# A change to a kernel

A Trainium2 kernel in raw Bass. Each change is traced through the code before it is run; then its result is given, and at the end why.

## The inputs

From the reference program:

~~~python
kernel_name = 'mk_decoder_preln_d4_seqx_r8_30cd80'
~~~

The reference program's inputs, by name, type and shape:

~~~text
x: float32 [8, 128, 256]
ctx_2048: float32 [8, 128, 256]
mask_BxS2_if1: int32 [8, 128]
mask_BxS2_bk0: bool [8, 128]
L0_attn_Wu: float32 [256, 256]
L0_attn_bu: float32 [256]
L0_attn_Wv: float32 [256, 256]
L0_attn_bv: float32 [256]
L0_attn_Wg1: float32 [64, 256]
L0_attn_bg1: float32 [64]
L0_attn_Wg2: float32 [256, 64]
L0_attn_bg2: float32 [256]
L0_attn_conv_w: float32 [256, 1, 3]
L0_attn_conv_b: float32 [256]
L0_xattn_w: float32 [256]
L0_xattn_u: float32 [256]
L0_ffn_router_w: float32 [32, 256]
L0_ffn_gate_w: float32 [32, 96, 256]
L0_ffn_up_w: float32 [32, 96, 256]
L0_ffn_down_w: float32 [32, 256, 96]
L1_attn_Wq: float32 [256, 256]
L1_attn_Wk: float32 [256, 64]
L1_attn_Wv: float32 [256, 64]
L1_attn_Wo: float32 [256, 256]
L1_xattn_wq: float32 [256, 2048]
L1_xattn_wk: float32 [256, 512]
L1_xattn_wv: float32 [256, 512]
L1_xattn_wo: float32 [2048, 256]
L1_xattn_wk_ctx: float32 [256, 512]
L1_xattn_wv_ctx: float32 [256, 512]
L1_xattn_q_norm_w: float32 [128]
L1_xattn_k_norm_w: float32 [128]
L1_ffn_gate_w: float32 [256, 8]
L1_ffn_gate_b: float32 [8]
L1_ffn_expert_w: float32 [8, 256, 256]
L1_ffn_expert_b: float32 [8, 256]
L2_attn_W_in: float32 [256, 1288]
L2_attn_conv_w: float32 [768, 4]
L2_attn_conv_b: float32 [768]
L2_attn_dt_bias: float32 [8]
L2_attn_A_log: float32 [8]
L2_attn_D_param: float32 [8]
L2_attn_norm_w: float32 [512]
L2_attn_W_out: float32 [512, 256]
L2_xattn_w_q: float32 [256, 256]
L2_xattn_w_k: float32 [64, 256]
L2_xattn_w_v: float32 [64, 256]
L2_xattn_w_o: float32 [256, 256]
L2_xattn_b_o: float32 [256]
L2_ffn_w_gate: float32 [1024, 256]
L2_ffn_w_up: float32 [1024, 256]
L2_ffn_w_down: float32 [256, 1024]
L3_attn_in_proj_w: float32 [2112, 256]
L3_attn_conv1d_weight: float32 [1536, 1, 4]
L3_attn_conv1d_bias: float32 [1536]
L3_attn_z_bias: float32 [512]
L3_attn_D: float32 [64]
L3_attn_out_proj_w: float32 [256, 512]
L3_ffn_Wr: float32 [16, 256]
L3_ffn_br: float32 [16]
L3_ffn_W1: float32 [1024, 256]
L3_ffn_W2: float32 [256, 1024]
~~~

## The kernel

This version passes the check below. Parts that the changes do not touch are left out, as marked.

~~~python
from contextlib import ExitStack
import numpy as np
import concourse.bass as bass
from concourse import mybir
P = 128
NB = 8
D = 256
N = NB * P
G = 512
BANKS = 8
NEG = -1e30
LOW, IMM = -3.0e38, -3.3e38
# ... lines 13 to 34 left out
KV, XH = 4, 16
UNITS = NB * 8
ROUNDS = -(-UNITS // 3)
EXP_COLS = 640
QUADS = NE // 4
QUAD_COLS = sum(W_QUAD.values())
# ... lines 41 to 47 stand in the diff
ARENA_B = 12288
V_WINDOWS = sum(W_L1A.values())
def offsets(sizes):
    at, out = 0, {}
# ... lines 52 to 55 left out
def plans():
# ... lines 57 to 71 left out
        l += [("wt",)] if m == 0 else []
        l += [("wr", q, g) for q in range(QUADS) if m == max(0, 3 * q - 1) for g in range(2)]
    p["l0f"] = l
    first = [[("k", g), ("q", 0, g), ("q", 1, g)] for g in range(2)]
# ... lines 76 to 83 stand in the diff
            l += [("k", w)] if r == 0 else []
            l += [("k2", w)] if r == sums_of_keys_at(w) else []
            l += [("q", w, hh) for hh in queries_at(w, r)]
            l += [("rq", w)] if r == 2 else []
# ... lines 88 to 113 left out
    for what, b in quantised_order():
        if what == "in":
            l += [(k, b, h) for h in range(2) for k in ("gate", "up")]
        else:
            l += [(what, b)]
# ... lines 119 to 161 left out
    return range(3 * r, min(3 * r + 3, UNITS)) if r >= 0 else ()
def l0f_down(m):
    if m <= CHUNKS - 2:
        return [(m - 1, (0, 1, 2, 3))] if m else []
# ... lines 166 to 177 stand in the diff
    return hidden_order()[{6: slice(0, 2), 7: slice(2, 4)}.get(k, slice(k - 4, k - 3) if k >= 8 else slice(0, 0))]
def banks(plan):
    job_of, bank_of, use_of, uses, turn = {}, [], [], [0] * BANKS, 0
# ... lines 181 to 192 left out
def build(nc, a, out):
    plan = plans()
    job_of, bank_of, use_of = banks(plan)
    with ExitStack() as ctx:
# ... lines 197 to 204 left out
        XN = sb("XN", NB * D)
# ... lines 206 to 234 left out
        ctx_w_in, kc_in, vc_in = sem("ctx_w_in"), [sem(f"kc_in{i}") for i in range(2)], [sem(f"vc_in{g}") for g in range(2)]
        parked = [sem(f"parked{i}") for i in range(3)]
# ... lines 237 to 239 left out
        class Handoff:
            def __init__(self, name):
                self.sem, self.given, self.taken = sem(name), 0, 0
            def give(self):
                self.given += 1
                return 1
            def next(self):
                self.taken += 1
                return self.taken
        act_to_pe, dve_to_pe = Handoff("act_to_pe"), Handoff("dve_to_pe")
        act_to_dve, dve_to_act = Handoff("act_to_dve"), Handoff("dve_to_act")
        dve_to_pool, pool_to_dve, pool_own = Handoff("dve_to_pool"), Handoff("pool_to_dve"), sem("pool_own")
        tables_ready, queries_out = sem("tables_ready"), Handoff("queries_out")
# ... lines 253 to 264 stand in the diff
        def stepper(name):
            own, latest = Handoff(name), []
            def step(to=own):
                if isinstance(to, int):
                    latest[:] = [bank_free[bank_of[to]], use_of[to] + 1]
                else:
                    to.give()
                    latest[:] = [to.sem, to.given]
                return latest[0], 1
            return step, lambda: tuple(latest)
        dve_step, dve_last = stepper("dve_own")
# ... lines 276 to 283 left out
        MAGIC = float(3 << 22)
        def r3(ap, b):
            return ap.rearrange("p (a b) -> p a b", b=b)
        def xt(c, lo, hi, T=None):
            return (T or XT)[:, c * N + lo:c * N + hi]
        sm = lambda lo, n: small[:, lo:lo + n]
# ... lines 290 to 294 left out
        def wk(lo, n, p0=0, p1=P):
            return work[p0:p1, lo:lo + n]
        def wkb(lo, n, p0=0, p1=P):
            return work[p0:p1, lo:lo + n // 2].bitcast(BF16)
# ... lines 299 to 303 left out
        parts, parts_t, pick = wkb(16384, NB * 96), wkb(16896, N, 0, 96), wkb(17408, 1024, 0, 96)
# ... lines 305 to 348 left out
        def l3a_step(n):
            return XN[:, (n % 4) * G:(n % 4 + 1) * G] if n % 4 < 2 else wk(15360 + (n % 4 - 2) * G, G)
# ... lines 351 to 354 left out
        def l2f_normed(g):
            return C[:, 0:1024] if g == 0 else XN[:, 1024:2048]
        def l2f_whole(g):
            return C[:, 1024:1536].bitcast(BF16) if g == 0 else wkb(8704, 1024)
        def l2f_xt(g):
            return C[:, 1536:2048].bitcast(BF16) if g == 0 else wkb(9216, 1024)
# ... lines 361 to 364 left out
        from_half = XN[:, 1024:2048]
        def l1x_p(u):
            return wk(16384, 1024) if u % 2 == 0 else XN[:, 0:1024]
        def l1x_pt(u):
            return wk(17408, 1024) if u % 2 == 0 else XN[:, 1024:2048]
        def l1x_q(w, hh):
            return wk((w % 2) * 2048 + hh * G, G)
# ... lines 372 to 374 left out
            return r3(wk(8192 + (w % 2) * 1024, 1024), D)[:, :, kc * P:(kc + 1) * P]
        def l1x_v(g, i, kc):
            return wk((12288 + i * 1024 if g == 0 else 6144 + i * 1024 if i < 2 else 8192 + i * 1024) + kc * G, G)
# ... lines 378 to 384 stand in the diff
            J = lambda *k: job_of[k]
            last = lambda layer: job_of[(layer,) + plan[layer][-1]]
            def load(arena, name, s):
# ... lines 388 to 407 left out
            for n, (kind, b) in enumerate(parking()):
# ... lines 409 to 420 left out
            def context_keys(w):
# ... lines 422 to 424 left out
                sp.dma_start(l1x_k(w, 0), k_park[4 * g:4 * g + 4, :, kv * P:(kv + 1) * P].rearrange("b d t -> d b t")).then_inc(kc_in[w % 2], 16)
# ... lines 426 to 446 left out
        def _(pool):
            both = WA[:, V_WINDOWS:V_WINDOWS + 2072 + 56]
            pool_steps = [1]
            nc.gpsimd.memset(sm(112, 4), -0.5).then_inc(pool_own, 1)
            pool.wait_ge(pool_own, 1)
            nc.gpsimd.memset(head_power, -0.5).then_inc(pool_own, 1)
            pool.wait_ge(pool_own, 2)
            pool_steps[0] += 1
            def roots():
                for g in range(2):
                    pool.wait_ge(dve_to_pool.sem, dve_to_pool.next())
                    var = r3(sm(64 + 8 * g, 8), 2)[:, :, 1]
                    nc.gpsimd.tensor_scalar(sm(116 + 4 * g, 4), var, 1e-5, None, ALU.add).then_inc(pool_own, 1)
                    pool_steps[0] += 1
                    pool.wait_ge(pool_own, pool_steps[0])
                    nc.gpsimd.tensor_tensor(sm(88 + 4 * g, 4), sm(116 + 4 * g, 4), sm(112, 4), ALU.pow).then_inc(pool_to_dve.sem, pool_to_dve.give())
            roots()
            pool.wait_ge(ident_in, 16)
            pool.wait_ge(pool_to_dve.sem, pool_to_dve.given)
# ... lines 466 to 481 left out
            for b in range(NB):
                pool.wait_ge(key_squares.sem, key_squares.next())
                nc.gpsimd.tensor_scalar(sm(320 + 4 * b, 4), sm(288 + 4 * b, 4), 1.0 / P, 1e-6, ALU.mult, ALU.add).then_inc(pool_own, 1)
                pool_steps[0] += 1
                pool.wait_ge(pool_own, pool_steps[0])
                nc.gpsimd.tensor_tensor(sm(352 + 4 * b, 4), sm(320 + 4 * b, 4), sm(112, 4), ALU.pow).then_inc(key_roots.sem, key_roots.give())
# ... lines 488 to 495 left out
            for k, n in enumerate(("k", "ks")):
# ... lines 497 to 501 left out
            def turn(q, cos, sin):
# ... lines 503 to 505 left out
                nc.gpsimd.tensor_tensor(h(t, 0), h(q, 64), bc(sin, 64, 64), ALU.mult).then_inc(pool_own, 1)
                nc.gpsimd.tensor_tensor(h(t, 64), h(q, 0), bc(sin, 0, 64), ALU.mult).then_inc(pool_own, 1)
                pool_steps[0] += 2
                pool.wait_ge(pool_own, pool_steps[0])
                nc.gpsimd.tensor_tensor(q, q, bc(cos, 0, P), ALU.mult).then_inc(pool_own, 1)
                pool_steps[0] += 1
                pool.wait_ge(pool_own, pool_steps[0])
                nc.gpsimd.tensor_tensor(q, q, t, ALU.add).then_inc(pool_own, 1)
                pool_steps[0] += 1
                pool.wait_ge(pool_own, pool_steps[0])
            pool.wait_ge(wb_in, 16)
            pool.wait_ge(key_rooted.sem, key_rooted.next())
            for w in range(8):
                kk = l1x_k(w, 1)
                for what in ("k", 0, 1, 2, 3):
                    if not turned_by_dve(w, what):
                        pool.wait_ge(to_turn.sem, to_turn.next())
                        if what == "k":
# ... lines 524 to 533 stand in the diff
                nc.gpsimd.tensor_scalar(sm(768 + lo, 16), sm(768 + lo, 16), P * 1e-6, None, ALU.add).then_inc(pool_own, 1)
# ... lines 535 to 540 stand in the diff
            nc.gpsimd.memset(both, 0.0).then_inc(windows_zero, 1)
            pool.wait_ge(windows_zero, 2)
            nc.gpsimd.tensor_copy(tri_halves[0:64, :], cst("tri", 0, 64)[:, 0:64]).then_inc(halves_ready, 1)
            pool.wait_ge(halves_ready, 1)
            nc.gpsimd.tensor_copy(tri_halves[64:128, :], cst("tri", 64, 128)[:, 64:128]).then_inc(halves_ready, 1)
            pool.wait_ge(halves_ready, 2)
            for b in range(NB):
                pool.wait_ge(gate_squares.sem, gate_squares.next())
                nc.gpsimd.tensor_scalar(sm(144 + b, 1), sm(144 + b, 1), 1.0 / 512, 1e-5, ALU.mult, ALU.add).then_inc(pool_own, 1)
                pool_steps[0] += 1
                pool.wait_ge(pool_own, pool_steps[0])
                nc.gpsimd.tensor_tensor(sm(152 + b, 1), sm(144 + b, 1), sm(112, 1), ALU.pow).then_inc(gate_roots.sem, gate_roots.give())
# ... lines 553 to 555 left out
            for i, n in enumerate(("gate", "up", "down")):
                w = W(WB, W_L2F, n)
                for step in range(3):
                    if done:
                        pool.wait_ge(weights_ready, done)
                    if step == 0:
                        ins = nc.gpsimd.tensor_scalar(w, w, sm(139 + i, 1), MAGIC, ALU.mult, ALU.add)
                    elif step == 1:
                        ins = nc.gpsimd.tensor_scalar(w, w, MAGIC - 1.0, MAGIC + 1.0, ALU.max, ALU.min)
                    else:
                        ins = nc.gpsimd.tensor_scalar(wq[:, i * 2048:(i + 1) * 2048], w, MAGIC, None, ALU.subtract)
                    ins.then_inc(weights_ready, 1)
                    done += 1
            def next_step(ins):
                ins.then_inc(pool_own, 1)
                pool_steps[0] += 1
                pool.wait_ge(pool_own, pool_steps[0])
            for g in range(2):
                pool.wait_ge(dve_to_pool.sem, dve_to_pool.next())
                var, rstd, t = r3(sm(64 + 8 * g, 8), 2)[:, :, 1], sm(88 + 4 * g, 4), sm(116 + 4 * g, 4)
                next_step(nc.gpsimd.tensor_scalar(t, var, 1e-5, None, ALU.add))
                nc.gpsimd.tensor_tensor(rstd, t, sm(112, 4), ALU.pow).then_inc(pool_to_dve.sem, pool_to_dve.give())
                pool.wait_ge(pool_to_dve.sem, pool_to_dve.given)
                next_step(nc.gpsimd.tensor_tensor(t, var, rstd, ALU.mult))
                next_step(nc.gpsimd.tensor_tensor(t, t, rstd, ALU.mult))
                next_step(nc.gpsimd.tensor_scalar(t, t, 1e-6, None, ALU.add))
                nc.gpsimd.tensor_tensor(sm(152 + 4 * g, 4), t, sm(112, 4), ALU.pow).then_inc(rms_to_dve.sem, rms_to_dve.give())
            def hidden_rms(g):
                t = sm(116 + 4 * g, 4)
                pool.wait_ge(squares_to_pool.sem, 4 * g + 4)
                next_step(nc.gpsimd.tensor_scalar(t, sm(144 + 4 * g, 4), 1.0 / 1024, 1e-6, ALU.mult, ALU.add))
# ... lines 587 to 618 stand in the diff
                scale(b)
            roots()
            pool.wait_ge(halves_ready, 2)
            pool.wait_ge(steps_ready, 1)
# ... lines 623 to 629 left out
            for g in range(2):
# ... lines 631 to 635 left out
                for u in range(32):
# ... lines 637 to 640 left out
                    nc.gpsimd.tensor_tensor(r3(l3a_step(n), 64), steps.unsqueeze(2).to_broadcast([P, 8, 64]),
                                            tri_halves.unsqueeze(1).to_broadcast([P, 8, 64]), ALU.mult).then_inc(half_steps.sem, half_steps.give())
# ... lines 643 to 645 left out
        def _(pe):
# ... lines 647 to 668 left out
            def ln(layer, halves=(0, 1)):
                transposes(layer, "ln", XN, True, halves)
# ... lines 671 to 691 left out
            def quantised_transposes(layer, g):
                pe.wait_ge(whole_input.sem, whole_input.next())
                o = begin(layer, "qt", g).bitcast(BF16)
                for c in range(2):
                    for i in range(4):
                        ins = nc.tensor.transpose(o[:, c * G + i * P:c * G + (i + 1) * P], l2f_whole(g)[:, i * D + c * P:i * D + (c + 1) * P], identb[:, :])
                end(ins)
            def heads(layer, wo, pad):
                kbd = r3(wk(0, 8 * N), N)
                for key in heads_plan(SUMS_AT if layer == "l2x" else None):
# ... lines 702 to 709 left out
                    if key[0] == "s":
# ... lines 711 to 723 left out
                        for u, o in zip(units, os):
                            r, b, c = 32 * (u % 4), u // 8, u // 4 % 2
                            end(mm(r3(o, P), XN[r:r + 32, c * N + b * P:c * N + (b + 1) * P],
# ... lines 727 to 798 left out
            for b in range(NB + 2):
                if b < NB:
                    for i, n in enumerate(("kc", "vc")):
# ... lines 802 to 829 left out
            for m in range(CHUNKS + 1):
                if m < CHUNKS:
# ... lines 832 to 834 left out
                    for g in range(2):
                        for i, n in enumerate(("gate", "up")):
# ... lines 837 to 851 left out
                for x, pairs in l0f_down(m):
                    if pairs[0] == 0:
                        pe.wait_ge(dve_to_pe.sem, dve_to_pe.next())
                    for bp in pairs:
                        o = begin("l0f", "acc", bp) if x == 0 else bank(J("l0f", "acc", bp))
                        for i in range(2):
                            b = 2 * bp + i
                            ins = nc.tensor.matmul(o[:, i * D:(i + 1) * D], l0f_h(x)[:, b * P:(b + 1) * P],
                                                   quad(x // 3, "down")[:, x % 3 * D:(x % 3 + 1) * D],
                                                   start=x == 0 and i == 0, stop=x == CHUNKS - 1, skip_group_check=True)
# ... lines 862 to 891 left out
            exchanged_and_spread(1)
            pe.wait_ge(act_to_pe.sem, act_to_pe.next())
            heads("l1a", w1("o"), None)
# ... lines 895 to 912 stand in the diff
                    if kv == 0 and r == 0:
                        need_xt("l1x", g)
                    if r == 0:
# ... lines 916 to 921 left out
                    for hh in queries_at(w, r):
                        o = begin("l1x", "q", w, hh)
                        h = 4 * kv + hh
# ... lines 925 to 958 left out
                if 3 <= t:
# ... lines 960 to 962 left out
                    for hh in range(4):
                        h = 4 * (x // 4 % 4) + hh
                        ins = mm(o[:, 0:D], C[:, (x % 3) * G + hh * P:(x % 3) * G + (hh + 1) * P],
                                 wx("o", h * D, h * D + D), hh == 0, hh == 3)
# ... lines 967 to 1019 left out
            for b in range(NB + 4):
                if b < NB:
                    pe.wait_ge(decay_steps.sem, decay_steps.next())
                    for hh in range(2):
                        o = begin("l2a", "seg", b, hh)
                        end(mm(o, cst("strict"), XN[:, (b % 2) * 1024 + hh * G:(b % 2) * 1024 + (hh + 1) * G], True, True))
# ... lines 1026 to 1070 left out
            for what, b in quantised_order():
                if what == "qt":
                    quantised_transposes("l2f", 1)
                if what == "in":
                    g, t = b // 4, b % 4 * P
                    for h in range(2):
                        for i, n in enumerate(("gate", "up")):
                            o = begin("l2f", n, b, h)
                            for c in range(2):
                                pe.wait_ge(*freed(J("l2f" if g else "l2x", "qt", g)))
                                ins = mm(o, l2f_xt(g)[:, c * G + t:c * G + t + P],
# ... lines 1082 to 1088 stand in the diff
                        ins = nc.tensor.transpose(o[:, m * P:(m + 1) * P], wkb(14336, 8192)[:, b * 1024 + m * P:b * 1024 + (m + 1) * P],
                                                  identb[:, :])
                    end(ins)
                if what == "o":
# ... lines 1093 to 1109 left out
            for g in range(2):
# ... lines 1111 to 1132 left out
                more = lambda o, l, r, e: nc.tensor.matmul(o, l, r, start=False, stop=e, skip_group_check=True)
                for t in range(20):
# ... lines 1135 to 1149 left out
                    if t % 2 and 3 <= t < 19:
# ... lines 1151 to 1156 left out
                        for k in range(2):
                            skip = wk(i * G + (c2 + k) * P, P)
                            for o, lo in ((ya, 0), (yb, 64)):
                                nc.tensor.matmul(o[:, k * 64:(k + 1) * 64], skip, cst("ident")[:, lo:lo + 64],
                                                 start=k == 0, stop=False, skip_group_check=True)
# ... lines 1162 to 1228 left out
            for k in range(2, 16 + 4):
                if k < 16:
                    hidden_units(*hidden_order()[k])
                if k == 5:
                    o = begin("l3f", "mt").bitcast(BF16)
                    pe.wait_ge(dve_to_pe.sem, dve_to_pe.next())
                    for b in range(NB):
                        ins = nc.tensor.transpose(o[0:16, b * P:(b + 1) * P], wkb(8192, 128)[:, b * 16:(b + 1) * 16], identb[:, :])
                    end(ins)
                for m, g in masks_at(k):
                    o = begin("l3f", "m", m, g)
                    pe.wait_ge(*freed(J("l3f", "mt")))
                    end(mm(o, wkb(8768, 1024, 0, 16)[:, 2 * m * 64:(2 * m + 2) * 64], wkb(8256, 1024, 0, 16)[:, g * G:(g + 1) * G], True, True))
# ... lines 1242 to 1250 left out
        def _(act):
# ... lines 1252 to 1263 left out
            def normalise(g):
                act.wait_ge(dve_to_act.sem, dve_to_act.next())
                for b in (4 * g + 1, 4 * g + 3):
                    f(XN[:, b * D:(b + 1) * D], X[:, b * D:(b + 1) * D], ACT.Identity,
                      bias=sm(80 + b, 1), scale=sm(88 + b, 1)).then_inc(*act_step(act_to_pe))
# ... lines 1269 to 1274 left out
            for g in range(2):
                j = J("l0a", "h", g)
                act.wait_ge(*full(j))
                f(wk(g * G, G, 0, 64), bank(j, 64), ACT.Relu, bias=vec("bg1", 0, p1=64)).then_inc(*act_step(j))
            for rc in range(2):
                if rc == 1:
                    evac("l0a", "ctx", CT, (0, 1))
                for g in range(2):
                    j = J("l0a", "gate", rc, g)
                    act.wait_ge(*full(j))
                    f(wk(1024 + rc * N + g * G, G), bank(j), ACT.Sigmoid, bias=vec("bg2", rc)).then_inc(*act_step(act_to_dve))
                    act.wait_ge(*act_last())
                    act.sem_inc(bank_free[bank_of[j]], 1)
# ... lines 1288 to 1291 left out
            for c in range(2):
# ... lines 1293 to 1295 left out
                f(e, kp, ACT.Exp, bias=sm(134 + c, 1)).then_inc(*act_step(act_to_dve))
            evicted = [0]
            def evict_to(j, scale=None):
# ... lines 1299 to 1303 left out
                if scale is None:
                    f(ctx_out(n), bank(j), ACT.Copy).then_inc(*act_step(j))
                else:
                    f(ctx_out(n), bank(j), ACT.Copy, scale=scale).then_inc(*act_step(j))
                act.wait_ge(*act_last())
                act.sem_inc(to_park.sem, to_park.give())
            for b in range(NB + 2):
# ... lines 1311 to 1318 left out
                if 1 <= b <= NB:
# ... lines 1320 to 1322 left out
                    for kv in range(KV):
                        f(ctx_keys(x)[:, kv * P:(kv + 1) * P], bank(j)[:, kv * P:(kv + 1) * P], ACT.Copy,
                          scale=sm(352 + 4 * x + kv, 1)).then_inc(*act_step(*([scaled_keys] if kv == KV - 1 else [])))
                    act.wait_ge(*act_last())
                    act.sem_inc(bank_free[bank_of[j]], 1)
# ... lines 1328 to 1352 left out
            def values(layer):
# ... lines 1354 to 1360 left out
                act.sem_inc(bank_free[bank_of[j]], 1)
            def block_keys(layer, c, g, src, *to):
                for i in range(4):
                    f(wk((4 * c + i) * N + g * G, G), src, ACT.Copy, scale=cst("blk")[:, i:i + 1]).then_inc(*act_step(*(to if i == 3 else ())))
            def input_norm(g):
                act.wait_ge(input_roots.sem, input_roots.next())
                for i in range(4):
                    b = 4 * g + i
# ... lines 1369 to 1375 stand in the diff
                act.wait_ge(*full(j))
                f(l2f_xt(g), bank(j).bitcast(BF16), ACT.Copy).then_inc(*act_step(j))
            def heads(layer):
                for key in heads_plan(SUMS_AT if layer == "l2x" else None):
# ... lines 1380 to 1386 left out
                    if layer == "l2x" and key[0] == "s" and key[1] == QUANT_AT[3]:
                        input_whole(0)
# ... lines 1389 to 1395 left out
                    if key[0] == "s":
# ... lines 1397 to 1399 left out
                        for h in range(4):
                            f(wk(12288 + (u % 8) * G + h * P, P), bank(j)[:, h * P:(h + 1) * P], ACT.Exp,
                              bias=sm(704 + (u % 8) * 4 + h, 1)).then_inc(*act_step(*([j] if h == 3 else [])))
# ... lines 1403 to 1424 left out
            values("l1a")
            spread_keys(1)
            act.wait_ge(*act_last())
# ... lines 1428 to 1435 stand in the diff
                        act.wait_ge(dve_to_act.sem, dve_to_act.next())
                        if s_ == 0 and t >= 2:
                            act.wait_ge(*full(J("l1x", "t", t - 2, 1)))
# ... lines 1439 to 1445 stand in the diff
                if w < 8:
                    if r == 0:
                        j = J("l1x", "k", w)
# ... lines 1449 to 1454 left out
                        f(l1x_sq(0), bank(j), ACT.Square).then_inc(*act_step(act_to_dve if turned_by_dve(w, "k") else to_turn))
                        act.wait_ge(*act_last())
                        act.sem_inc(bank_free[bank_of[j]], 1)
# ... lines 1458 to 1463 stand in the diff
                    for hh in queries_at(w, r):
                        j = J("l1x", "q", w, hh)
                        act.wait_ge(*full(j))
                        if w >= 1:
                            act.wait_ge(*full(J("l1x", "rt", w - 1) if hh == 0 else J("l1x", "rq", w - 1)))
                        f(l1x_q(w, hh), bank(j), ACT.Copy).then_inc(*act_step())
                        f(l1x_sq(1 + hh), bank(j), ACT.Square).then_inc(*act_step(act_to_dve if turned_by_dve(w, hh) else to_turn))
                        act.wait_ge(*act_last())
                        act.sem_inc(bank_free[bank_of[j]], 1)
# ... lines 1473 to 1494 left out
                if w < 8 and r == 2:
# ... lines 1496 to 1499 left out
                    act.sem_inc(bank_free[bank_of[j]], 1)
            ln("l1f")
            evac_logits("l1f", "r")
            for n in range(32):
# ... lines 1504 to 1506 left out
                for i in range(2):
                    f(t[:, i * D:(i + 1) * D], t[:, i * D:(i + 1) * D], ACT.Relu,
                      scale=wk(5376, 64)[:, (2 * bp + i) * 8 + e:(2 * bp + i) * 8 + e + 1]).then_inc(*act_step(*([act_to_dve] if i else [])))
# ... lines 1510 to 1513 left out
            def own_tap(j, dst, tap, bias):
                act.wait_ge(*full(j))
                f(dst, bank(j), ACT.Identity, scale=tap, bias=bias).then_inc(*act_step(act_to_dve))
            def softplus(lo, n, rates=None):
# ... lines 1518 to 1520 left out
                f(wk(lo + n, n), wk(lo + n, n), ACT.Exp, scale=-1.0).then_inc(*act_step())
# ... lines 1522 to 1524 left out
                f(wk(lo + n, n), wk(lo + n, n), ACT.Ln, bias=vec("one")).then_inc(*act_step(act_to_dve))
# ... lines 1526 to 1548 left out
            for b in range(NB + 3):
                for hh in range(2 if b < NB else 0):
                    j = J("l2a", "seg", b, hh)
# ... lines 1552 to 1554 left out
                    f(wk(14336 + (b % 2) * 1024 + hh * G, G), bank(j), ACT.Exp).then_inc(*act_step(j))
# ... lines 1556 to 1566 left out
            for c in range(2):
                for g in range(2):
                    j = J("l2x", "q", c, g)
                    act.wait_ge(*full(j))
                    f(XN[:, c * N + g * G:c * N + (g + 1) * G], bank(j), ACT.Copy, scale=float(8 ** -0.5)).then_inc(*act_step(j))
# ... lines 1572 to 1575 left out
            act.sem_inc(act_to_pe.sem, act_to_pe.give())
            heads("l2x")
            def gates(b):
                for h in range(2):
# ... lines 1580 to 1583 left out
                    if h == 0 and b % 4 == 0:
                        act.wait_ge(input_scales.sem, input_scales.next())
                    f(l2f_gate(b)[:, h * G:(h + 1) * G], bank(j), ACT.Silu, scale=sm(184 + b, 1)).then_inc(*act_step(act_to_dve))
            squared = []
            def squares(b):
                for h in range(2):
                    act.wait_ge(*freed(J("l2f", "up", b, h)))
                if b >= 2:
                    act.wait_ge(*squared[b - 2])
                f(wk(11264 if b % 2 == 0 else 13312, 1024), wk(b * 1024, 1024), ACT.Square,
                  accum_out=sm(144 + b, 1)).then_inc(*act_step(squares_to_pool))
                squared.append(act_last())
            def whole(b):
                act.wait_ge(scaled_hidden.sem, scaled_hidden.next())
                f(wkb(14336, 8192)[:, b * 1024:(b + 1) * 1024], wk(b * 1024, 1024), ACT.Identity, bias=less_magic).then_inc(*act_step(whole_by_act))
            def hidden_evac(b):
                j = J("l2f", "ht", b)
                act.wait_ge(*full(j))
                if b >= 4:
                    act.wait_ge(*full(J("l2f", "o", b - 4)))
                f(XT[:, :].bitcast(BF16)[:, (b % 4) * 1024:(b % 4 + 1) * 1024], bank(j).bitcast(BF16), ACT.Copy).then_inc(*act_step(j))
            gates(0)
            gates(1)
            squares(0)
# ... lines 1608 to 1615 stand in the diff
            squares(4)
            whole(0)
# ... lines 1618 to 1626 stand in the diff
            f(h4, h4, ACT.Identity, scale=sm(168 + 4, 1), bias=plus_magic).then_inc(*act_step())
            act.wait_ge(*act_last())
            f(wkb(14336, 8192)[:, 4 * 1024:5 * 1024], h4, ACT.Identity, bias=less_magic).then_inc(*act_step(whole_by_act))
            whole(5)
            hidden_evac(4)
            whole(6)
            whole(7)
            hidden_evac(6)
            ln("l3a")
            softplus(13312, 512)
            for g in range(2):
# ... lines 1638 to 1644 left out
                for cc in range(4):
                    j = J("l3a", "z", 4 * g + cc)
                    act.wait_ge(*full(j))
                    f(wk(8192 + cc * G, G), bank(j), ACT.Silu, bias=vec("z_bias", cc)).then_inc(*act_step(j))
# ... lines 1649 to 1676 left out
            for g in range(2):
                act.wait_ge(dve_to_act.sem, dve_to_act.next())
                f(wk(g * G, G), wk(g * G, G), ACT.Exp, scale=1.0 / 16).then_inc(*act_step(act_to_dve))
                act.wait_ge(*act_last())
                act.sem_inc(act_to_pe.sem, act_to_pe.give())
# ... lines 1682 to 1691 left out
            for k, (m, g) in enumerate(hidden_order()):
# ... lines 1693 to 1696 left out
                act.sem_inc(bank_free[bank_of[j]], 1)
                if k == 5:
                    j = J("l3f", "mt")
                    act.wait_ge(*full(j))
                    f(wkb(8256, 1024, 0, 16), bank(j, 16).bitcast(BF16), ACT.Copy).then_inc(*act_step(j))
        @block.vector
        def _(dve):
# ... lines 1704 to 1712 left out
            def roots(g, *to):
                mean = r3(sm(64 + 8 * g, 8), 2)[:, :, 0]
                dve.wait_ge(pool_to_dve.sem, pool_to_dve.next())
                v.scalar_tensor_tensor(sm(80 + 4 * g, 4), mean, -1.0, sm(88 + 4 * g, 4), ALU.mult, ALU.mult).then_inc(*dve_step(*to))
            def normalise(b, *to):
                v.tensor_scalar(XN[:, b * D:(b + 1) * D], X[:, b * D:(b + 1) * D],
                                sm(64 + 2 * b, 1), sm(88 + b, 1), ALU.subtract, ALU.mult).then_inc(*dve_step(*to))
# ... lines 1720 to 1741 left out
            v.memset(less_magic, -MAGIC).then_inc(*dve_step())
            v.memset(plus_magic, MAGIC).then_inc(*dve_step())
# ... lines 1744 to 1806 left out
            v.scalar_tensor_tensor(sm(134, 2), vec("u"), 0.0, sm(132, 2), ALU.min, ALU.subtract).then_inc(*dve_step())
# ... lines 1808 to 1854 left out
            def softmax_top(j, n, k, wt, bias=None):
# ... lines 1856 to 1859 left out
                v.tensor_tensor(r3(lg, n), r3(bank(j, P, NB * n), n),
                                sm(96, NB).unsqueeze(2).to_broadcast([P, NB, n]), ALU.subtract).then_inc(*dve_step(dve_to_act))
                dve.wait_ge(*dve_last())
                dve.sem_inc(bank_free[bank_of[j]], 1)
# ... lines 1864 to 1888 left out
            for part in range(1, 3):
                rest = wk(5632, NB * NE)
                v.tensor_tensor(r3(rest, NE), r3(wt if part == 1 else rest, NE), r3(parts, 96)[:, :, 32 * part - 32:32 * part], ALU.subtract).then_inc(*dve_step())
# ... lines 1892 to 1894 left out
            for m in range(CHUNKS):
# ... lines 1896 to 1911 left out
                if m % 3 == 2 and q + 2 < QUADS:
                    dve.wait_ge(*dve_last())
                    dve.sem_inc(dve_to_act.sem, dve_to_act.give())
# ... lines 1915 to 1935 left out
            def dequant(g, at, i, *to):
                v.tensor_scalar(sm(at + 4 * g, 4), sm(160 + 4 * g, 4), 1.0 / 127.0, wm[:, i:i + 1], ALU.mult, ALU.mult).then_inc(*dve_step(*to))
            def quantise_input(g, step):
                normed = l2f_normed(g)
# ... lines 1940 to 1946 left out
                if step == 1:
# ... lines 1948 to 1952 left out
                    dequant(g, 192, 1, input_scales)
                if step == 2:
                    for i in range(4):
                        xb = normed[:, i * D:(i + 1) * D]
                        v.tensor_scalar(xb, xb, sm(168 + 4 * g + i, 1), MAGIC, ALU.mult, ALU.add).then_inc(*dve_step(*([scaled_input] if i == 3 and g == 0 else [])))
                dve.wait_ge(*dve_last())
            def products(b):
                for h in range(2):
                    dve.wait_ge(act_to_dve.sem, act_to_dve.next())
                    dve.sem_inc(bank_free[bank_of[J("l2f", "gate", b, h)]], 1)
                    j = J("l2f", "up", b, h)
                    dve.wait_ge(*full(j))
                    v.scalar_tensor_tensor(wk(b * 1024 + h * G, G), bank(j), sm(192 + b, 1), l2f_gate(b)[:, h * G:(h + 1) * G],
                                           ALU.mult, ALU.mult).then_inc(*dve_step(j))
            def maxima(b):
# ... lines 1968 to 1973 stand in the diff
                dve.sem_inc(hidden_scales.sem, hidden_scales.give())
                dequant(g, 200, 2)
                dve.wait_ge(*dve_last())
            def hidden_evac(b):
                j = J("l2f", "ht", b)
                dve.wait_ge(*full(j))
                if b >= 4:
                    dve.wait_ge(*full(J("l2f", "o", b - 4)))
                v.tensor_copy(XT[:, :].bitcast(BF16)[:, (b % 4) * 1024:(b % 4 + 1) * 1024], bank(j).bitcast(BF16)).then_inc(*dve_step(j))
# ... lines 1983 to 2032 left out
            for g in range(2):
# ... lines 2034 to 2043 left out
                for c in range(2):
                    scale = float(8 ** -0.5)
                    dst = XN[:, c * N + g * G:c * N + (g + 1) * G]
                    j = J("l1a", "qs", c, g)
                    dve.wait_ge(*full(j))
                    v.scalar_tensor_tensor(r3(t, P), r3(bank(j), P), scale, tb(cst("sin1")), ALU.mult, ALU.mult).then_inc(*dve_step(j))
                    j = J("l1a", "q", c, g)
                    v.scalar_tensor_tensor(r3(dst, P), r3(bank(j), P), scale, tb(cst("cos1")), ALU.mult, ALU.mult).then_inc(*dve_step(j))
# ... lines 2052 to 2059 left out
            v.tensor_scalar(ksin, cst("sinx"), vec("kn"), -1.0, ALU.mult, ALU.mult).then_inc(*dve_step(key_rooted))
# ... lines 2061 to 2071 left out
                v.tensor_tensor(q, q, t, ALU.add).then_inc(*dve_step())
                dve.wait_ge(*dve_last())
            def first_turn(r):
                kk = l1x_k(0, 1)
# ... lines 2076 to 2088 stand in the diff
            for t in range(-3, 36):
                w, r = (t - 1) // 4 + 1, (t - 1) % 4
                base = 704 + (t % 4) * 16
                if 4 <= t:
# ... lines 2093 to 2100 left out
                if 0 <= t < 32:
                    for s_ in range(2):
                        j = J("l1x", "s", t, s_)
                        dve.wait_ge(*full(j))
                        v.tensor_reduce(sm(base + 2 * s_, 2), r3(bank(j), D), AX.X, ALU.max).then_inc(*dve_step())
                        dve.wait_ge(*dve_last())
                        if t % 4 == 0 and s_ == 0:
                            dve.wait_ge(head_roots.sem, head_roots.next())
                        v.scalar_tensor_tensor(sm(base + 4 + 2 * s_, 2), sm(base + 2 * s_, 2), -1.0,
                                               sm(640 + (t // 4 % 4) * 16 + (t % 4) * 4 + s_ * 2, 2), ALU.mult, ALU.mult).then_inc(*dve_step(dve_to_act))
                if w == 0:
                    first_turn(r)
                if 0 <= t < 32:
                    dve.wait_ge(act_to_dve.sem, act_to_dve.next())
                    dve.wait_ge(act_to_dve.sem, act_to_dve.next())
                    v.reciprocal(sm(base + 12, 4), sm(base + 8, 4)).then_inc(*dve_step())
                    dve.wait_ge(*dve_last())
# ... lines 2118 to 2123 stand in the diff
                    dve.wait_ge(*full(j))
                    if x >= 2:
                        dve.wait_ge(*full(J("l1x", "pv", x - 2)))
                    v.tensor_copy(l1x_pt(x)[:, 0:G], bank(j)).then_inc(*dve_step(j))
                if 1 <= w < 8 and r == 1:
                    root(w)
# ... lines 2130 to 2144 left out
            for n in range(32 + 2):
                if n < 32:
# ... lines 2147 to 2152 left out
                    dve.sem_inc(bank_free[bank_of[j]], 1)
# ... lines 2154 to 2172 left out
            def conv(j, dst, taps):
# ... lines 2174 to 2180 left out
                dve.sem_inc(bank_free[bank_of[j]], 1)
# ... lines 2182 to 2185 left out
            for g in range(2):
                for cc in range(6):
                    if (g, cc) == (1, 2):
# ... lines 2189 to 2192 left out
                        dve.sem_inc(dve_to_act.sem, dve_to_act.give())
# ... lines 2194 to 2199 left out
            for what in ("rates", "logarithm"):
# ... lines 2201 to 2205 left out
            for b in range(NB + 5):
                if b < NB:
                    if b >= 2:
                        dve.wait_ge(*full(J("l2a", "seg", b - 2, 1)))
                    v.tensor_tensor(r3(XN[:, (b % 2) * 1024:(b % 2 + 1) * 1024], P), b8(am[:, b * 8:(b + 1) * 8], P),
# ... lines 2211 to 2228 left out
                if 2 <= b < NB + 2:
# ... lines 2230 to 2238 left out
                    dve.sem_inc(dve_to_act.sem, dve_to_act.give())
# ... lines 2240 to 2262 left out
            hidden_factors(0)
            products(5)
            maxima(4)
# ... lines 2266 to 2274 stand in the diff
            scaled_residual("l2f", 1, 200)
            scaled_residual("l2f", 2, 200)
            scaled_residual("l2f", 3, 200)
            hidden_evac(5)
            scaled_residual("l2f", 4, 200)
            hidden_evac(7)
# ... lines 2281 to 2289 left out
            dve.sem_inc(bank_free[bank_of[j]], 1)
# ... lines 2291 to 2300 left out
            dve.sem_inc(steps_ready, 1)
            for g in range(2):
# ... lines 2303 to 2306 left out
                for i in range(4):
                    b = 4 * g + i
                    xb = bank(J("l3a", "x", b))
                    v.tensor_tensor(r3(wk(i * G, G), 8), r3(xb, 8), b8(rx[:, b * 64:(b + 1) * 64], 8), ALU.mult).then_inc(*dve_step())
                    v.tensor_tensor(r3(l3a_xa(i), 8), r3(xb[0:64, :], 8),
                                    to_end[:, i * 64:(i + 1) * 64].unsqueeze(2).to_broadcast([64, 64, 8]), ALU.mult).then_inc(*dve_step(dve_to_act))
                dve.wait_ge(*dve_last())
                dve.sem_inc(dve_to_pe.sem, dve_to_pe.give())
# ... lines 2315 to 2370 left out
            for g in range(2):
# ... lines 2372 to 2375 left out
                v.tensor_tensor(r3(wk(g * G, G), P), r3(bank(j), P), b8(sm(128 + 4 * g, 4), P), ALU.subtract).then_inc(*dve_step(dve_to_act))
                dve.wait_ge(*dve_last())
                dve.sem_inc(bank_free[bank_of[j]], 1)
# ... lines 2379 to 2409 left out
            v.tensor_tensor(r3(lg, 16), r3(lg, 16), b8(sm(128, 8), 16), ALU.subtract).then_inc(*dve_step(dve_to_act))
# ... lines 2411 to 2419 left out
            v.tensor_copy(r3(wkb(8768, 1024, 0, 16), 64), cst("ident", 0, 16)[:, 0:16].unsqueeze(2).to_broadcast([16, 16, 64])).then_inc(*dve_step())
            v.tensor_scalar(r3(wkb(8192, 128), 16), r3(vals, width)[:, :, 0:16], IMM, None, ALU.is_equal).then_inc(*dve_step(dve_to_pe))
# ... lines 2422 to 2515 left out
~~~

## The check

Each version is built for the chip and then run in the instruction-level simulator with its race detector on. The run must end, and the outputs must be finite and agree with the reference within bounds. A version can fail by a data race, a semaphore race, a deadlock, NaN or inf, wrong values, a read of memory that it has not written, or a refusal by the build. The simulator fills memory that was never written with NaN and refuses most reads of bytes that still belong to an earlier tile.

## Change 1, to the kernel above

~~~diff
--- before.py
+++ after.py
@@ -41,7 +41,7 @@
 QUAD_SLOTS = 4
 CHUNKS = 3 * QUADS
 L1F_NORM = 21
-POOL_WHOLE = (1, 2, 3)
+DVE_WHOLE = (2, 3)
 QUANT_AT = (54, 57, 60, 63)
 SUMS_AT = 7
 ARENA_A = 5632
@@ -76,8 +76,8 @@
     then = [[("qs", 0, g), ("kr", 0, g), ("qs", 1, g), ("kr", 1, g)] for g in range(2)]
     p["l1a"] = ln[:2] + first[0] + ln[2:] + then[0] + first[1] + [("v",)] + then[1] + heads_plan()
     l = list(ln)
-    for t in range(-4, 35):
-        w, r = t // 4 + 1, t % 4
+    for t in range(-5, 35):
+        w, r = projected_at(t)
         if 0 <= t < 32:
             l += [("s", t, 0), ("s", t, 1)]
         if w < 8:
@@ -166,12 +166,14 @@
     if m == CHUNKS - 1:
         return [(m - 1, (0, 1))]
     return [(m - 1, (0, 1)), (m - 2, (2, 3)), (m - 1, (2, 3))]
+def projected_at(t):
+    return (t + 5) // 4, (t + 5) % 4
 def queries_at(w, r):
     return ((2, 3), (0, 1), (), ())[r] if w == 0 else ((0, 1), (2, 3), (), ())[r]
 def values_at(w, r):
     return ((), (), (0, 1), (2, 3))[r] if w == 0 else (r,) if w == 4 else ()
 def sums_of_keys_at(w):
-    return 2 if w == 0 else 1
+    return (2, 0)[w] if w < 2 else 1
 def hidden_order():
     return [(0, 0), (1, 0), (0, 1), (1, 1)] + [(m, g) for m in range(2, 8) for g in range(2)]
 def masks_at(k):
@@ -253,12 +255,14 @@
         halves_ready, steps_ready, rates_ready = sem("halves_ready"), sem("steps_ready"), sem("rates_ready")
         half_steps, turned, head_squares, head_roots = Handoff("half_steps"), Handoff("turned"), Handoff("head_squares"), Handoff("head_roots")
         to_turn, key_normed, key_rooted = Handoff("to_turn"), Handoff("key_normed"), Handoff("key_rooted")
+        first_scaled, first_rooted = Handoff("first_scaled"), Handoff("first_rooted")
         key_squares, key_roots, scaled_keys, to_park = Handoff("key_squares"), Handoff("key_roots"), Handoff("scaled_keys"), Handoff("to_park")
         weight_sums, weight_scales, weights_ready = sem("weight_sums"), sem("weight_scales"), sem("weights_ready")
         gate_squares, gate_roots = Handoff("gate_squares"), Handoff("gate_roots")
         squares_to_pool, rms_to_dve = Handoff("squares_to_pool"), Handoff("rms_to_dve")
         input_scales, scaled_hidden = Handoff("input_scales"), Handoff("scaled_hidden")
-        whole_by_pool, whole_by_act = Handoff("whole_by_pool"), Handoff("whole_by_act")
+        whole_by_dve, whole_by_act, scaled_for_dve = Handoff("whole_by_dve"), Handoff("whole_by_act"), Handoff("scaled_for_dve")
+        scaled_second = Handoff("scaled_second")
         input_normed, scaled_input, whole_input = Handoff("input_normed"), Handoff("scaled_input"), Handoff("whole_input")
         input_roots, hidden_scales = Handoff("input_roots"), Handoff("hidden_scales")
         decay_steps, decayed_scores, gated_y = Handoff("decay_steps"), Handoff("decayed_scores"), Handoff("gated_y")
@@ -378,7 +382,7 @@
         pool_rot = WB[:, 6144:6144 + G]
         qcos, qsin, kcos, ksin = (sm(128 + i * P, P) for i in range(4))
         def turned_by_dve(w, what):
-            return w == 0 and what != 2 and what != 3
+            return w == 0
         l1x_root, head_sums = WA[:, 4400:4400 + G], l1x_sq(1)
         @block.sync
         def _(sp):
@@ -524,10 +528,8 @@
                             turn(kk, kcos, ksin)
                         else:
                             turn(r3(l1x_q(w, what), P), qcos, qsin)
-                pool.wait_ge(key_rooted.sem, key_rooted.next())
-                if w == 0:
-                    pool.sem_inc(turned.sem, turned.give())
-                else:
+                if w > 0:
+                    pool.wait_ge(key_rooted.sem, key_rooted.next())
                     nc.gpsimd.tensor_tensor(kk, kk, r3(l1x_root, P), ALU.mult).then_inc(turned.sem, turned.give())
                 lo = w % 4 * 16
                 pool.wait_ge(head_squares.sem, head_squares.next())
@@ -535,6 +537,11 @@
                 pool_steps[0] += 1
                 pool.wait_ge(pool_own, pool_steps[0])
                 nc.gpsimd.tensor_tensor(sm(640 + lo, 16), sm(768 + lo, 16), head_power, ALU.pow).then_inc(head_roots.sem, head_roots.give())
+                pool.wait_ge(head_roots.sem, head_roots.given)
+                if w == 0:
+                    pool.wait_ge(key_rooted.sem, key_rooted.next())
+                    pool.sem_inc(turned.sem, turned.give())
+                    pool.wait_ge(first_scaled.sem, first_scaled.next())
             roots()
             roots()
             pool.wait_ge(*full(job_of["l2a", "z", NB - 1]))
@@ -587,32 +594,12 @@
                 nc.gpsimd.tensor_tensor(sm(152 + 4 * g, 4), t, sm(112, 4), ALU.pow).then_inc(rms_to_dve.sem, rms_to_dve.give())
             def scale(b):
                 h = wk(b * 1024, 1024)
-                ins = nc.gpsimd.tensor_scalar(h, h, sm(168 + b, 1), MAGIC, ALU.mult, ALU.add)
-                if b in POOL_WHOLE:
-                    next_step(ins)
-                else:
-                    ins.then_inc(scaled_hidden.sem, scaled_hidden.give())
-            def whole(b):
-                nc.gpsimd.tensor_scalar(wkb(14336, 8192)[:, b * 1024:(b + 1) * 1024], wk(b * 1024, 1024), MAGIC, None,
-                                        ALU.subtract).then_inc(whole_by_pool.sem, whole_by_pool.give())
-            pool.wait_ge(input_scales.sem, 2)
-            for b in range(4, NB):
-                xb = XN[:, b * D:(b + 1) * D]
-                ins = nc.gpsimd.tensor_scalar(xb, xb, sm(168 + b, 1), MAGIC, ALU.mult, ALU.add)
-                if b < NB - 1:
-                    ins.then_inc(pool_own, 1)
-                    pool_steps[0] += 1
-            next_step(ins)
-            nc.gpsimd.tensor_scalar(l2f_whole(1), l2f_normed(1), MAGIC, None, ALU.subtract).then_inc(whole_input.sem, whole_input.give())
+                to = scaled_for_dve if b in DVE_WHOLE else scaled_hidden
+                nc.gpsimd.tensor_scalar(h, h, sm(168 + b, 1), MAGIC, ALU.mult, ALU.add).then_inc(to.sem, to.give())
             hidden_rms(0)
             pool.wait_ge(hidden_scales.sem, hidden_scales.next())
-            scale(0)
-            scale(1)
-            whole(1)
-            scale(2)
-            whole(2)
-            scale(3)
-            whole(3)
+            for b in range(4):
+                scale(b)
             hidden_rms(1)
             pool.wait_ge(hidden_scales.sem, hidden_scales.next())
             for b in range(5, NB):
@@ -895,18 +882,18 @@
             ln("l1x")
             pe.wait_ge(wb_in, 16)
             wx = lambda n, *k, **kw: W(WB, W_L1X, n, *k, **kw)
-            for t in range(-4, 35):
-                w, r = t // 4 + 1, t % 4
+            for t in range(-5, 35):
+                w, r = projected_at(t)
                 if 0 <= t < 32:
-                    if r == 0:
+                    if t % 4 == 0:
                         pe.wait_ge(turned.sem, turned.next())
-                        pe.wait_ge(kc_in[(w - 1) % 2], 16 * ((w - 1) // 2 + 1))
+                        pe.wait_ge(kc_in[t // 4 % 2], 16 * (t // 8 + 1))
                     for s_ in range(2):
                         o = begin("l1x", "s", t, s_)
                         mm(r3(o, D)[:, :, P:D], identb[:, :], r3(causalb[:, 0:2 * P], P), True, True)
                         for i in range(2):
-                            ins = nc.tensor.matmul(o[:, i * D:(i + 1) * D], l1x_q(t // 4, 2 * s_ + i)[:, r * P:(r + 1) * P],
-                                                   wk(8192 + (t // 4 % 2) * 1024 + r * D, D), start=False, stop=True, skip_group_check=True)
+                            ins = nc.tensor.matmul(o[:, i * D:(i + 1) * D], l1x_q(t // 4, 2 * s_ + i)[:, t % 4 * P:(t % 4 + 1) * P],
+                                                   wk(8192 + (t // 4 % 2) * 1024 + t % 4 * D, D), start=False, stop=True, skip_group_check=True)
                         end(ins)
                 if w < 8:
                     g, kv = w // 4, w % 4
@@ -1082,7 +1069,7 @@
                                          wq[:, i * 2048 + c * 1024 + h * G:i * 2048 + c * 1024 + (h + 1) * G], c == 0, c == 1)
                             end(ins)
                 if what == "ht":
-                    whole = whole_by_pool if b in POOL_WHOLE else whole_by_act
+                    whole = whole_by_dve if b in DVE_WHOLE else whole_by_act
                     pe.wait_ge(whole.sem, whole.next())
                     o = begin("l2f", "ht", b).bitcast(BF16)
                     for m in range(8):
@@ -1369,7 +1356,8 @@
                     f(l2f_normed(g)[:, i * D:(i + 1) * D], X[:, b * D:(b + 1) * D], ACT.Identity,
                       bias=sm(80 + b, 1), scale=sm(88 + b, 1)).then_inc(*act_step(*([input_normed] if i == 3 else [])))
             def input_whole(g):
-                act.wait_ge(scaled_input.sem, scaled_input.next())
+                scaled = scaled_second if g else scaled_input
+                act.wait_ge(scaled.sem, scaled.next())
                 f(l2f_whole(g), l2f_normed(g), ACT.Identity, bias=less_magic).then_inc(*act_step(whole_input))
             def quantised_evac(layer, g):
                 j = J(layer, "qt", g)
@@ -1428,8 +1416,8 @@
             act.sem_inc(act_to_pe.sem, act_to_pe.give())
             heads("l1a")
             ln("l1x")
-            for t in range(-4, 34):
-                w, r = t // 4 + 1, t % 4
+            for t in range(-5, 34):
+                w, r = projected_at(t)
                 if 0 <= t < 32:
                     for s_ in range(2):
                         j = J("l1x", "s", t, s_)
@@ -1439,7 +1427,7 @@
                         for i in range(2):
                             q = 2 * s_ + i
                             f(l1x_p(t)[:, q * D:(q + 1) * D], bank(j)[:, i * D:(i + 1) * D], ACT.Exp,
-                              bias=sm(704 + (t % 4) * 16 + 4 + q, 1), scale=sm(640 + (t // 4 % 4) * 16 + r * 4 + q, 1),
+                              bias=sm(704 + (t % 4) * 16 + 4 + q, 1), scale=sm(640 + (t // 4 % 4) * 16 + t % 4 * 4 + q, 1),
                               accum_out=sm(704 + (t % 4) * 16 + 8 + q, 1)).then_inc(*act_step(*([act_to_dve] if i == 1 else [])))
                         act.wait_ge(*act_last())
                         act.sem_inc(bank_free[bank_of[j]], 1)
@@ -1458,6 +1446,8 @@
                     if r == sums_of_keys_at(w):
                         j = J("l1x", "k2", w)
                         act.wait_ge(*full(j))
+                        if w == 1:
+                            act.wait_ge(first_rooted.sem, first_rooted.next())
                         f(l1x_root, bank(j), ACT.Sqrt, bias=vec("eps6"), scale=1.0 / P).then_inc(*act_step(key_normed))
                         act.wait_ge(*act_last())
                         act.sem_inc(bank_free[bank_of[j]], 1)
@@ -1608,8 +1598,9 @@
             gates(2)
             squares(1)
             gates(3)
+            input_whole(1)
+            squares(2)
             quantised_evac("l2f", 1)
-            squares(2)
             squares(3)
             gates(4)
             gates(5)
@@ -1618,9 +1609,11 @@
             gates(6)
             hidden_evac(0)
             gates(7)
+            whole(1)
             squares(5)
             squares(6)
             squares(7)
+            hidden_evac(1)
             hidden_evac(2)
             h4 = wk(4 * 1024, 1024)
             act.wait_ge(hidden_scales.sem, 2)
@@ -1968,6 +1961,9 @@
                 for h in range(2):
                     dve.wait_ge(*freed(J("l2f", "up", b, h)))
                 v.tensor_reduce(sm(160 + b, 1), wk(b * 1024, 1024), AX.X, ALU.max, apply_absolute_value=True).then_inc(*dve_step())
+            def hidden_whole(b):
+                dve.wait_ge(scaled_for_dve.sem, scaled_for_dve.next())
+                v.tensor_scalar(wkb(14336, 8192)[:, b * 1024:(b + 1) * 1024], wk(b * 1024, 1024), MAGIC, None, ALU.subtract).then_inc(*dve_step(whole_by_dve))
             def hidden_factors(g):
                 activation_scales(g)
                 dve.wait_ge(*dve_last())
@@ -2076,13 +2072,15 @@
                 if r == 0:
                     dve.wait_ge(act_to_dve.sem, act_to_dve.next())
                     rotate(kk, kcos, ksin)
-                    for hh in range(2):
+                    for n, hh in enumerate((2, 3, 0, 1)):
                         dve.wait_ge(act_to_dve.sem, act_to_dve.next())
+                        if n == 2:
+                            root(0)
+                            dve.wait_ge(*dve_last())
+                            v.tensor_tensor(kk, kk, r3(l1x_root, P), ALU.mult).then_inc(*dve_step(first_rooted))
+                            dve.wait_ge(*dve_last())
                         rotate(r3(l1x_q(0, hh), P), qcos, qsin)
-                if r == 1:
-                    root(0)
-                    dve.wait_ge(*dve_last())
-                    v.tensor_tensor(kk, kk, r3(l1x_root, P), ALU.mult).then_inc(*dve_step(key_rooted))
+                    dve.sem_inc(key_rooted.sem, key_rooted.give())
             def root(w):
                 dve.wait_ge(key_normed.sem, key_normed.next())
                 v.reciprocal(l1x_root, l1x_root).then_inc(*dve_step(*([key_rooted] if w else [])))
@@ -2118,6 +2116,9 @@
                     for q in range(4):
                         pq = l1x_p(t)[:, q * D:(q + 1) * D]
                         v.tensor_scalar(pq, pq, sm(base + 12 + q, 1), None, ALU.mult).then_inc(*dve_step(*([dve_to_pe] if q == 3 else [])))
+                    if t == 0:
+                        dve.wait_ge(*dve_last())
+                        dve.sem_inc(first_scaled.sem, first_scaled.give())
                 if 1 <= t < 33:
                     x = t - 1
                     j = J("l1x", "t", x, 0)
@@ -2266,9 +2267,10 @@
             products(6)
             maxima(5)
             products(7)
+            hidden_whole(2)
             maxima(6)
             maxima(7)
-            hidden_evac(1)
+            hidden_whole(3)
             scaled_residual("l2f", 0, 200)
             hidden_factors(1)
             hidden_evac(3)
~~~

### Trace

1. The diff, in order.
   - Constants: `POOL_WHOLE = (1, 2, 3)` gives way to `DVE_WHOLE = (2, 3)`.
   - The l1x plan runs from t=-5 with `projected_at(t)`; `sums_of_keys_at(1)` becomes 0. This moves PSUM bank turns.
   - New semaphores: `first_scaled`, `first_rooted`, `whole_by_dve`, `scaled_for_dve`, `scaled_second`. `whole_by_pool` is removed.
   - `turned_by_dve` becomes `w == 0`.
   - Pool l1x: at w=0 the `key_rooted` wait and the `turned` give move after the head roots, and a `first_scaled` wait follows.
   - Pool l2f: `whole`, the scaling of XN blocks 4..7, the write of `l2f_whole(1)` and its `whole_input` give are all removed. `scale` now signals `scaled_for_dve` or `scaled_hidden`.
   - PE: score indices are rewritten in `t`; `whole_by_dve` is awaited for "ht".
   - ACT: `input_whole` picks `scaled_second` when g=1; the l1x loop shifts; a `first_rooted` wait is added; `input_whole(1)`, `whole(1)` and `hidden_evac(1)` are added.
   - DVE: `hidden_whole`, a reordered `first_turn`, a `first_scaled` give at t=0; `hidden_evac(1)` is replaced by `hidden_whole(2)` and `hidden_whole(3)`.

2. Loop shift. `projected_at(-5)` = (0,0), (-4) = (0,1), (-3) = (0,2), (-1) = (1,0), (0) = (1,1), (3) = (2,0), (26) = (7,3), (27) = (8,0). The projections come one trip earlier than under `t // 4 + 1`. PE, the plan and ACT all use the same function, so the job order agrees. The score operands change from `r` to `t % 4`, which equals the old `r`. The key wait goes from `(w - 1)` to `t // 4`; at t=8 that gives kc_in[0] and 16*(8//8+1)=32, the old value. These agree.

3. Does the earlier projection overwrite queries still being read? `l1x_q(2, hh)` shares `(w % 2) * 2048` with w=0, whose last scores are t=3. ACT writes q(2,0) in trip t=3, r=0. Earlier in that trip ACT handles both score jobs of t=3, and its exponentials read their banks, so the score matmuls must have ended. TensorE matmuls complete in program order, so the earlier readers are done too. The query overlap closes. The guards on the key buffer are in omitted lines.

4. DVE `first_turn`. The DVE range from -3 keeps `(t - 1) // 4 + 1`, so t=-3 gives w=0, r=0. It takes one `act_to_dve` for the key, then four for queries (2, 3, 0, 1). ACT issues at w=0: key square at r=0, queries 2,3 at r=0 and 0,1 at r=1, all sent to `act_to_dve` because `turned_by_dve(0, ...)` is now true. Five gives, five takes, same order. At n=2, `root(0)` waits `key_normed`, which ACT gives at w=0, r=2, after queries 0 and 1. Nothing there needs DVE first in the printed lines.

5. `l1x_root` reuse: w=1 now takes its square root at r=0, t=-1. ACT waits `first_rooted.next()` = 1, given by `v.tensor_tensor(kk, kk, r3(l1x_root, P), ALU.mult).then_inc(*dve_step(first_rooted))`. The read of the old root precedes the rewrite. That question closes.

6. Pool at w=0 waits `key_rooted` for the second value; the first came from the `ksin` write, the second from `dve.sem_inc(key_rooted.sem, key_rooted.give())` after `first_turn`. Then Pool gives `turned`, which PE takes at t=0. Pool waits `first_scaled`, given by DVE at t=0 after the softmax scaling. That needs the scores of t=0, their exponentials and the head roots, all obtainable without Pool's w=1 work: ACT reaches t=0 after w=1, r=0, and its query waits there concern "rt" or "rq" of w=0, which are PE jobs. No cycle appears.

7. Hidden activations in l2f. `scale(2)` and `scale(3)` give `scaled_for_dve`; `hidden_whole(2)` and `(3)` take it: 2 against 2. `scale(0)` and `scale(1)` give `scaled_hidden`; ACT `whole(0)` and the new `whole(1)` take those two, and 5, 6, 7 follow. PE takes `whole_by_dve` for 2 and 3, and `whole_by_act` otherwise. ACT runs wholes 0, 1, then 4, then 5, 6, 7. For "ht" 1 the evacuation moves to ACT. These counts match. The DVE operation is a `tensor_scalar` between SBUF operands, a form already used there.

8. The quantised input for g=1. Formerly Pool did `tensor_scalar(xb, xb, sm(168 + b, 1), MAGIC, ...)` for b=4..7 and then wrote `l2f_whole(1)` with `.then_inc(whole_input.sem, whole_input.give())`. Both are gone. ACT is to replace the second with `input_whole(1)`, which begins `scaled = scaled_second if g else scaled_input` and `act.wait_ge(scaled.sem, scaled.next())`. For g=1 that is `scaled_second.sem >= 1`. Who increments it?

9. Candidates. The name `scaled_second` appears in the diff twice: its Handoff declaration and this wait. It did not exist before the change, so no unchanged line, printed or left out, can give it. The natural giver is `quantise_input`, step 2: `dve_step(*([scaled_input] if i == 3 and g == 0 else []))`. That line is not in the diff; for g=1 the list is empty and the step goes to DVE's own semaphore. Whether DVE calls `quantise_input(1, 2)` is in omitted lines, but even then `scaled_second` stays at 0. Calling `next()` on a Handoff only counts in Python and increments nothing on the chip.

10. Consequence. After `gates(3)`, ACT blocks on `scaled_second` >= 1. It never writes `l2f_whole(1)`, so `whole_input` does not reach its second value. PE blocks in `quantised_transposes("l2f", 1)`. ACT's `squares(2)` and `squares(3)` never run, so Pool's `hidden_rms(0)`, which waits `squares_to_pool.sem, 4 * g + 4` = 4, sees only two. DVE's `hidden_whole(2)` then waits for `scaled_for_dve` that Pool cannot give. All these engines stop on every schedule.

11. Weighing: the l1x rework holds on the printed lines, with some key-buffer guards unseen, so an earlier race is only possible. The wait without any giver is certain. The forecast is that the run reaches l2f and stops there, with ACT waiting on `scaled_second`.

Verdict before the run: it deadlocks (chance of passing: 3 in 100).

### Result

The version deadlocked.

~~~text
DeadlockException: Deadlock detected!
simulate(): machine quiescent with 18 timeline(s) still parked — deadlock:
  core 0 I-11603: parked on SemWait { wait: SyncWait { sync_type: semaphore, id: 180, ant_name: Some("scaled_second"), wait_mode: sem_ge_imm, wait_value: Some(1), wait_reg: None }, receive_overhead_ns: 8 }
  core 0 I-15156: parked on SemWait { wait: SyncWait { sync_type: semaphore, id: 145, ant_name: Some("act_to_dve"), wait_mode: sem_ge_imm, wait_value: Some(134), wait_reg: None }, receive_overhead_ns: 11 }
  core 0 I-178: parked on SemWait { wait: SyncWait { sync_type: semaphore, id: 105, ant_name: Some("bank_full5"), wait_mode: sem_ge_imm, wait_value: Some(133), wait_reg: None }, receive_overhead_ns: 0 }
  core 0 I-6386: parked on SemWait { wait: SyncWait { sync_type: semaphore, id: 183, ant_name: Some("whole_input"), wait_mode: sem_ge_imm, wait_value: Some(2), wait_reg: None }, receive_overhead_ns: 12 }
  core 0 I-760: parked on SemWait { wait: SyncWait { sync_type: semaphore, id: 173, ant_name: Some("squares_to_pool"), wait_mode: sem_ge_imm, wait_value: Some(4), wait_reg: None }, receive_overhead_ns: 35 }
[cut]
~~~

## Trying a fix

Steps 8 to 10 found it: `scaled_second`, awaited at 1, has no giver. PE's `whole_input` at 2 and `squares_to_pool` at 4 follow. Pool's removed scaling also needs a replacement. The printed step 1, which gives `input_scales`, can supply both before blocks 4 to 7 need them.

~~~diff
--- before.py
+++ after.py
@@ -1945,8 +1945,10 @@
                     dequant(g, 184, 0)
                     dequant(g, 192, 1, input_scales)
-                if step == 2:
+                    if g:
+                        dve.wait_ge(*dve_last())
+                if step == 2 or (step == 1 and g):
                     for i in range(4):
                         xb = normed[:, i * D:(i + 1) * D]
-                        v.tensor_scalar(xb, xb, sm(168 + 4 * g + i, 1), MAGIC, ALU.mult, ALU.add).then_inc(*dve_step(*([scaled_input] if i == 3 and g == 0 else [])))
+                        v.tensor_scalar(xb, xb, sm(168 + 4 * g + i, 1), MAGIC, ALU.mult, ALU.add).then_inc(*dve_step(*([scaled_second if g else scaled_input] if i == 3 else [])))
                 dve.wait_ge(*dve_last())
             def products(b):
~~~

DVE scales XN blocks 4 to 7 once their factors are complete, and its fourth operation raises `scaled_second` to 1, so `input_whole(1)` and then PE can go on. If a left-out line already calls `quantise_input(1, 2)`, the blocks would be scaled twice; the removed Pool scaling makes that unlikely. The order of "ht" 1 against the last "in" jobs is left out, so a second deadlock at `whole(1)` remains possible. Chance of passing: 77 in 100.

The patched version passed the check.

The run confirms that the deadlock is gone and the outputs agree; the patched version was not run on a chip. The patch cures the fault and keeps the l1x and hidden-activation moves. DVE now does the four scalings, before step 1 returns. That `quantise_input(1, 1)` is called in left-out lines was inferred from `input_scales` reaching 2. The added wait was not tested alone. Pool, after a wait for `input_scales`, is another place for the scalings.

## Why change 1 failed

The rule is in the code: a semaphore wait needs an increment on the chip, and `next()` only counts in Python. Before the change, Pool scaled the blocks and wrote `l2f_whole(1)` itself, ordered by its `next_step(ins)` wait, so ACT needed no signal. A chip would hang as well; the Trainium skill's page on debugging hangs names unsatisfiable semaphore waits as a cause.

The trace in hindsight. Steps 8 to 10 decided it: the removed Pool block, the wait without a giver, and the blocked engines behind it. Steps 8 and 9 hold, and so does step 10 except for its sentence on DVE. DVE does not reach `hidden_whole(2)`: `products(4)` stands before it and waits on `act_to_dve` for gates that ACT would compute only after the blocked call. The message shows a wait on `act_to_dve` parked at 134. Step 9's count of the name is right: one line declares it, and the other picks the semaphore for the wait. Step 10's "sees only two" is right as well: only `squares(0)` and `squares(1)` precede the blocked call.

Steps 3 and 6 rested partly on left-out lines for the key buffer and the "rt" and "rq" jobs. The patched version leaves the l1x rework as it is and passes, which settles those doubts for the simulator.

To carry over. When a change moves work off an engine and introduces a new semaphore for it, find the line that increments that semaphore, and check that the deleted block's arithmetic, not only its signal, still happens somewhere.
